# Rescheduling of mask, row-power and weight-splitting work across the GpSimd, ScalarE and VectorE streams in the attention projection loop

A Trainium2 kernel in raw Bass, reviewed for correctness before it was run.

## The reference

~~~python
import numpy as np
import jax
import jax.numpy as jnp
def _softmax(x, axis=-1):
    return jax.nn.softmax(x, axis=axis)
def _gelu(x):
    return jax.nn.gelu(x, approximate=True)
def _silu(x):
    return jax.nn.silu(x)
def _sigmoid(x):
    return jax.nn.sigmoid(x)
def _layernorm(x, axis=-1, eps=1e-05):
    m = jnp.mean(x, axis=axis, keepdims=True)
    v = jnp.var(x, axis=axis, keepdims=True)
    return (x - m) / jnp.sqrt(v + eps)
def _scatter_add(tgt, idx, src, axis=0):
    return tgt.at[idx].add(src)
def _segment_sum(src, seg, n):
    return jax.ops.segment_sum(src, seg, n)
kernel_name = 'mk_cond_resid_d4_seqx_r4_cccbc9'
def setup_inputs(seed: int=0):
    np.random.seed(seed)
    _w = jnp.asarray
    def _rec_inputs():
        import jax
        import jax.numpy as jnp
        _rk = jax.random.key(seed)
        x = 8.748e-05 + 1 * jax.random.normal(jax.random.fold_in(_rk, 1), (4, 512, 512), jnp.float32)
        _lenS = 512 - jax.random.randint(jax.random.fold_in(_rk, 7), (4,), 0, max(1, 512 // 4) + 1, jnp.int32)
        _lenS2 = 512 - jax.random.randint(jax.random.fold_in(_rk, 8), (4,), 0, max(1, 512 // 4) + 1, jnp.int32)
        fside_BxSx1_0 = -0.00499425 + 1.0058 * jax.random.normal(jax.random.fold_in(_rk, 11), (4, 512, 1), jnp.float32)
        cond_2048 = 0.00513981 + 1.0024 * jax.random.normal(jax.random.fold_in(_rk, 12), (4, 512), jnp.float32)
        return (x, fside_BxSx1_0, cond_2048)
    x, fside_BxSx1_0, cond_2048 = _rec_inputs()
    def _L0_cond_setup():
        import jax, jax.numpy as jnp
        import numpy as np
        G, N, K = (16, 512, 5120)
        key = jax.random.key(seed)
        k1, k2, k3 = jax.random.split(key, 3)
        return {'emb_s': jax.random.normal(k1, (G, N, 1), dtype=jnp.float32), 'emb_t': jax.random.normal(k2, (G, 1, N), dtype=jnp.float32), 'attention_weights': jax.random.normal(k3, (G, N, N), dtype=jnp.float32), 'k': K}
    _L0_cond_all = _L0_cond_setup()
    _L0_cond_in = {k: v for k, v in _L0_cond_all.items() if k in ()}
    del _L0_cond_all
    def _L1_cond_setup():
        import jax, jax.numpy as jnp
        import numpy as np
        HEADS = 16
        EPS = 1e-06
        def _rms_norm(x, g):
            xf = x.astype(jnp.float32)
            y = xf * jax.lax.rsqrt(jnp.mean(xf * xf, axis=-1, keepdims=True) + EPS)
            return y.astype(x.dtype) * g
        key = jax.random.key(seed)
        ks = jax.random.split(key, 6)
        b, n, dim, emb_dim = (4, 512, 512, 512)
        d_head = dim // HEADS
        return {'x': jax.random.normal(ks[0], (b, n, dim), jnp.float32), 'emb': jax.random.normal(ks[1], (b, 1, emb_dim), jnp.float32), 'W_emb': jax.random.normal(ks[2], (emb_dim, 2 * dim), jnp.float32) * emb_dim ** (-0.5), 'b_emb': jnp.zeros((2 * dim,), jnp.float32), 'g_norm': jnp.ones((dim,), jnp.float32), 'W_qkv': jax.random.normal(ks[3], (dim, 3 * dim), jnp.float32) * dim ** (-0.5), 'g_q': jnp.ones((d_head,), jnp.float32), 'g_k': jnp.ones((d_head,), jnp.float32), 'W_out': jax.random.normal(ks[4], (dim, dim), jnp.float32) * dim ** (-0.5)}
    _L1_cond_all = _L1_cond_setup()
    _L1_cond_in = {k: v for k, v in _L1_cond_all.items() if k in ('W_emb', 'b_emb', 'g_norm', 'W_qkv', 'g_q', 'g_k', 'W_out')}
    del _L1_cond_all
    def _L2_cond_setup():
        import jax, jax.numpy as jnp
        import numpy as np
        B, T, D = (16, 128, 512)
        key = jax.random.key(seed)
        k0, k1, k2, k3 = jax.random.split(key, 4)
        scale = 1.0 / np.sqrt(D)
        return {'initial_state': jax.random.normal(k0, (B, D), jnp.float32), 'inputs': jax.random.normal(k1, (B, T, D), jnp.float32), 'W_ih': jax.random.normal(k2, (D, 3 * D), jnp.float32) * scale, 'W_hh': jax.random.normal(k3, (D, 3 * D), jnp.float32) * scale, 'b_ih': jnp.zeros((3 * D,), jnp.float32), 'b_hh': jnp.zeros((3 * D,), jnp.float32)}
    _L2_cond_all = _L2_cond_setup()
    _L2_cond_in = {k: v for k, v in _L2_cond_all.items() if k in ('W_ih', 'W_hh', 'b_ih', 'b_hh')}
    del _L2_cond_all
    def _L3_cond_setup():
        import jax, jax.numpy as jnp
        import numpy as np
        N, C, L_IN, L_OUT = (32, 64, 512, 512)
        key = jax.random.key(seed)
        k1, k2 = jax.random.split(key)
        inp = jax.random.normal(k1, (N, C, L_IN), dtype=jnp.float32)
        grid = jax.random.uniform(k2, (N, L_OUT), dtype=jnp.float32) * 2.0 - 1.0
        return {'input': inp, 'grid': grid, 'padding_mode': 1, 'align_corners': 1}
    _L3_cond_all = _L3_cond_setup()
    _L3_cond_in = {k: v for k, v in _L3_cond_all.items() if k in ()}
    del _L3_cond_all
    return {'x': x, 'fside_BxSx1_0': fside_BxSx1_0, 'cond_2048': cond_2048, 'L1_cond_W_emb': _L1_cond_in['W_emb'], 'L1_cond_b_emb': _L1_cond_in['b_emb'], 'L1_cond_g_norm': _L1_cond_in['g_norm'], 'L1_cond_W_qkv': _L1_cond_in['W_qkv'], 'L1_cond_g_q': _L1_cond_in['g_q'], 'L1_cond_g_k': _L1_cond_in['g_k'], 'L1_cond_W_out': _L1_cond_in['W_out'], 'L2_cond_W_ih': _L2_cond_in['W_ih'], 'L2_cond_W_hh': _L2_cond_in['W_hh'], 'L2_cond_b_ih': _L2_cond_in['b_ih'], 'L2_cond_b_hh': _L2_cond_in['b_hh']}
def reference(x, fside_BxSx1_0, cond_2048, L1_cond_W_emb, L1_cond_b_emb, L1_cond_g_norm, L1_cond_W_qkv, L1_cond_g_q, L1_cond_g_k, L1_cond_W_out, L2_cond_W_ih, L2_cond_W_hh, L2_cond_b_ih, L2_cond_b_hh):
    import jax
    import jax.numpy as jnp
    def _L0_cond_ref(emb_s, emb_t, attention_weights, k):
        import jax, jax.numpy as jnp
        import numpy as np
        G, N, K = (16, 512, 5120)
        g, n = (emb_s.shape[0], emb_s.shape[1])
        adj = emb_s * emb_t
        att = jax.nn.softmax(attention_weights, axis=-1) * (1.0 / np.sqrt(n).astype(np.float32))
        adj = adj * att
        diag = jnp.arange(n)
        adj = adj.at[:, diag, diag].set(-jnp.inf)
        flat = adj.reshape(g, n * n)
        _, idx = jax.lax.top_k(flat, k)
        rows = jnp.arange(g)[:, None]
        out = jnp.zeros((g, n * n), dtype=adj.dtype).at[rows, idx].set(1.0)
        return out.reshape(g, n, n)
    def _L1_cond_ref(x, emb, W_emb, b_emb, g_norm, W_qkv, g_q, g_k, W_out):
        import jax, jax.numpy as jnp
        import numpy as np
        HEADS = 16
        EPS = 1e-06
        def _rms_norm(x, g):
            xf = x.astype(jnp.float32)
            y = xf * jax.lax.rsqrt(jnp.mean(xf * xf, axis=-1, keepdims=True) + EPS)
            return y.astype(x.dtype) * g
        b, n, dim = x.shape
        h = HEADS
        d = dim // h
        scale_shift = emb @ W_emb + b_emb
        scale, shift = jnp.split(scale_shift, 2, axis=-1)
        xn = _rms_norm(x, g_norm) * (1.0 + scale) + shift
        qkv = xn @ W_qkv
        qkv = qkv.reshape(b, n, 3, h, d)
        q, k, v = jnp.moveaxis(qkv, 2, 0)
        q = jnp.swapaxes(q, 1, 2)
        k = jnp.swapaxes(k, 1, 2)
        v = jnp.swapaxes(v, 1, 2)
        q = _rms_norm(q, g_q)
        k = _rms_norm(k, g_k)
        logits = jnp.einsum('bhqd,bhkd->bhqk', q, k) * d ** (-0.5)
        attn = jax.nn.softmax(logits, axis=-1)
        o = jnp.einsum('bhqk,bhkd->bhqd', attn, v)
        o = jnp.swapaxes(o, 1, 2).reshape(b, n, dim)
        return o + o @ W_out
    def _L2_cond_ref(initial_state, inputs, W_ih, W_hh, b_ih, b_hh):
        import jax, jax.numpy as jnp
        import numpy as np
        B, T, D = (16, 128, 512)
        def cell(h, x):
            gi = x @ W_ih + b_ih
            gh = h @ W_hh + b_hh
            i_r, i_z, i_n = jnp.split(gi, 3, axis=-1)
            h_r, h_z, h_n = jnp.split(gh, 3, axis=-1)
            r = jax.nn.sigmoid(i_r + h_r)
            z = jax.nn.sigmoid(i_z + h_z)
            n = jnp.tanh(i_n + r * h_n)
            h_new = (1.0 - z) * n + z * h
            return (h_new, h_new)
        xs = jnp.swapaxes(inputs, 0, 1)
        _, hs = jax.lax.scan(cell, initial_state, xs)
        return jnp.swapaxes(hs, 0, 1)
    def _L3_cond_ref(input, grid, padding_mode, align_corners):
        import jax, jax.numpy as jnp
        import numpy as np
        N, C, L_IN, L_OUT = (32, 64, 512, 512)
        L = input.shape[2]
        if align_corners:
            ix = (grid + 1.0) * 0.5 * (L - 1)
        else:
            ix = ((grid + 1.0) * L - 1.0) * 0.5
        x0 = jnp.floor(ix)
        w1 = ix - x0
        w0 = 1.0 - w1
        i0 = x0.astype(jnp.int32)
        i1 = i0 + 1
        i0c = jnp.clip(i0, 0, L - 1)
        i1c = jnp.clip(i1, 0, L - 1)
        v0 = jnp.take_along_axis(input, i0c[:, None, :], axis=2)
        v1 = jnp.take_along_axis(input, i1c[:, None, :], axis=2)
        if padding_mode:
            return w0[:, None, :] * v0 + w1[:, None, :] * v1
        else:
            m0 = ((i0 >= 0) & (i0 < L)).astype(input.dtype)
            m1 = ((i1 >= 0) & (i1 < L)).astype(input.dtype)
            return (w0 * m0)[:, None, :] * v0 + (w1 * m1)[:, None, :] * v1
    x = x + _L0_cond_ref(fside_BxSx1_0, cond_2048[:, None, :], x, 5120)
    x = x + _L1_cond_ref(x, cond_2048[:, None, :], L1_cond_W_emb, L1_cond_b_emb, L1_cond_g_norm, L1_cond_W_qkv, L1_cond_g_q, L1_cond_g_k, L1_cond_W_out)
    x = x + _L2_cond_ref(cond_2048, x, L2_cond_W_ih, L2_cond_W_hh, L2_cond_b_ih, L2_cond_b_hh)
    x = x + _L3_cond_ref(x, cond_2048, 1, 1)
    return x
_drawn_inputs = setup_inputs
def setup_inputs(seed=0):
    import zlib
    import numpy as np
    out = dict(_drawn_inputs(seed))
    spreads = {'L1_cond_b_emb': (0.0, 0.1),
     'L1_cond_g_norm': (1.0, 0.2),
     'L1_cond_g_q': (1.0, 0.6),
     'L1_cond_g_k': (1.0, 0.6),
     'L2_cond_b_ih': (0.0, 0.314),
     'L2_cond_b_hh': (0.0, 0.461)}
    factors = {}
    for name, (base, spread) in spreads.items():
        noise = np.random.default_rng([zlib.crc32(name.encode()), seed]).standard_normal(out[name].shape)
        drawn = base * np.exp(spread * noise) if base else spread * noise
        out[name] = jnp.asarray(drawn.astype(out[name].dtype))
    for name, factor in factors.items():
        out[name] = (out[name] * factor).astype(out[name].dtype)
    return out
~~~

## The kernel before

This version passed the check below.

Parts that the change does not touch are left out, as marked.

~~~python
from contextlib import ExitStack
import itertools
import concourse.bass as bass
from concourse import mybir
from concourse.alu_op_type import AluOpType as ALU
FP32 = mybir.dt.float32
FP16 = mybir.dt.float16
INT32 = mybir.dt.int32
INT16 = mybir.dt.int16
UINT16 = mybir.dt.uint16
ACT = mybir.ActivationFunctionType
AX = mybir.AxisListType
P = 128
B, S, D = 4, 512, 512
NT = S // P
NC = D // P
TOPK = 5120
HEADS = 16
DH = D // HEADS
HPG = P // DH
QK = 2 * HEADS
GATES = 3
EPS = 1e-6
LOWEST = -3.0e38
N_VALUES = S * D
PER = NT * D
HIGH_BITS, LOW_BITS = 15, 16
VECTORS = (("cond", 0, B * NC), ("fside", 16, B * NT), ("b_emb", 32, 2 * NC), ("g_norm", 40, NC),
           ("b_ih", 44, 3 * NC), ("b_hh", 56, 3 * NC))
VEC_ROWS = 68
FIRST_HIGH = B
FIRST_ABOVE = FIRST_HIGH + B * HIGH_BITS
FIRST_LOW = FIRST_ABOVE + B
COUNTS = FIRST_LOW + B * LOW_BITS
UNITS = [(g, t, pair) for g in range(NC) for t in range(NT) for pair in range(2)]
AHEAD = 2
TURNS = 2 * NT
LONG = 64
LENGTHS = [32, 32] + [LONG] * ((S - 64) // LONG)
STARTS = [sum(LENGTHS[:q]) for q in range(len(LENGTHS))]
CHUNKS = len(LENGTHS)
CHUNK_AT = [(q, ss) for q, length in enumerate(LENGTHS) for ss in range(length)]
HALF_ROW = D // 2
ROW_GROUPS = 2
COPIES = 5
SEMAPHORES = """
# ... lines 47 to 84 left out
def side_table():
    table, number = {}, 12
    for s, groups, pace in side_plan():
        queue = []
        for group in groups:
            queue += [(group, number, i) for i in range(16 if group[0] == "gates" else NC)]
            number += 1
        for at in range(0, len(queue), pace):
# ... lines 93 to 96 left out
SIDE = side_table()
BANK_USE = [("gates", 0, j) for j in range(12)] + [group for _, groups, _ in side_plan() for group in groups]
def side_done(s):
    return [(group, number % 2) for group, number, part in SIDE.get(s, ()) if part[-1] == (15 if group[0] == "gates" else NC - 1)]
FREE = [st for st in range(2 * LONG) if st >= LONG and not side_done(st)]
PLACE_STEPS = {st: i for i, st in enumerate(range(44, 44 + 3 * B))}
HAT_STEPS = {st: i for i, st in enumerate(FREE[:2 * B * NC])}
SPLITS = {8 + c: (2, c) for c in range(NC)}
# ... lines 105 to 113 left out
ADDS = add_table()
def side_taken(s, bank_use):
    kind, *args = BANK_USE[bank_use]
    return ("gates_in", 12 * args[0] + args[1] + 1) if kind == "gates" else ("rows_out", args[0] + 1)
class Kernel:
    def __init__(self, nc, ctx, args):
# ... lines 120 to 122 left out
        self.sem = {n: ctx.enter_context(nc.semaphore(n)) for n in SEMAPHORES}
        self.psum = ctx.enter_context(nc.psum_tensor("psum", [P, 8, 512], FP32))
# ... lines 125 to 127 left out
        self.regions = {n: ctx.enter_context(nc.sbuf_tensor(f"region_{n}", [P, int(k * 256)], FP32))
                        for n, k in kib.items()}
        self.layout()
    def view(self, region, at_kib, dtype, *shape):
# ... lines 132 to 139 left out
        sizes = {f"d{i}": s for i, s in enumerate(shape[1:], 1)}
        return flat.rearrange(f"p ({names}) -> p {names}", **sizes) if len(shape) > 1 else flat
    def small(self, name, *shape, dtype=FP32):
        return self.ctx.enter_context(self.nc.sbuf_tensor(name, [P, *shape], dtype))
    def bank(self, i, *shape, at=0):
# ... lines 145 to 149 left out
        flat = self.banks[i][:, at:at + n]
        return flat.rearrange(f"p ({names}) -> p {names}", **sizes) if len(shape) > 1 else flat
    def layout(self):
        view, small = self.view, self.small
# ... lines 154 to 276 left out
R_BANK, Z_BANK, N_BANK, SIDE_BANK = (0, 3), (1, 4), (2, 5), (6, 7)
# ... lines 278 to 311 left out
def pool_program(e, k):
    s = k.sem
    e.memset(k.ident[:], 0.0).then_inc(s["const"], 1)
    e.memset(k.ident16[:], 0.0).then_inc(s["const"], 1)
    e.memset(k.ones[:], 1.0).then_inc(s["const"], 1)
    e.memset(k.ones16[:], 1.0).then_inc(s["const"], 1)
    e.memset(k.zero[:], 0.0).then_inc(s["const"], 1)
    e.wait_ge(s["const"], 5)
    for m in (k.ident, k.ident16):
        e.affine_select(out=m[:], in_=m[:], compare_op=ALU.not_equal, fill=1.0, base=0, pattern=[[-1, P]],
                        channel_multiplier=1).then_inc(s["const"], 1)
    e.affine_select(out=k.before[:], in_=k.ones[:], compare_op=ALU.is_gt, fill=0.0, base=0, pattern=[[1, P]],
                    channel_multiplier=-1).then_inc(s["const"], 1)
    e.iota(k.feature[:], [[P, NC]], base=0, channel_multiplier=1, allow_small_or_imprecise_dtypes=True).then_inc(s["const"], 1)
    e.wait_ge(s["prepared"], 3)
    e.partition_all_reduce(k.absmax[:], k.most[:], P, bass.bass_isa.ReduceOp.max).then_inc(s["absmax"], 1)
    for b in range(B):
        for t in range(NT):
            e.wait_ge(s["weighted"], 6 * b + 3 + t)
            e.affine_select(out=k.v[:, b, t, t * P:(t + 1) * P], in_=k.v[:, b, t, t * P:(t + 1) * P], compare_op=ALU.not_equal,
                            fill=LOWEST, base=0, pattern=[[-1, P]], channel_multiplier=1).then_inc(s["diagonal"], 1)
    pool_mask(e, k, 0, range(NT))
    for b in range(B):
        for t in range(NT):
            pool_keys(e, k, b, t)
            if t == 0 and b == B - 1:
                e.wait_ge(s["hh_most"], NC + 1)
                e.partition_all_reduce(k.hh[0][:], k.hh_chunk_most[:, NC:], P, bass.bass_isa.ReduceOp.max).then_inc(s["absmax"], 1)
            if b + 1 < B:
                pool_mask(e, k, b + 1, MASK_TILES[t])
            if t == 0 and b:
                pool_out_adds(e, k, b - 1)
            if t and b == B - 1:
                for c in WEIGHT_CHUNKS[t]:
                    pool_keep_weights(e, k, c)
        for g in range(NC):
            e.wait_ge(s["inv_weight"], NC * b + g + 1)
            e.wait_ge(s["stack_turned"], 2 * TURNS * (b + 1))
            if b:
                e.wait_ge(s["w_out"], NC * b)
                e.wait_ge(s["plus_o"], NC * b)
            e.tensor_copy(k.oT[:, g].rearrange("p (t h d) -> p t h d", t=NT, h=HPG),
                          k.inv_weight[:].unsqueeze(3).broadcast_to([P, NT, HPG, DH])).then_inc(s["inv_spread"], 1)
            if b == B - 1:
                if g == 0:
                    e.wait_ge(s["ih_most"], NC + 1)
                    e.partition_all_reduce(k.ih[0][:], k.ih_chunk_most[:, NC:], P, bass.bass_isa.ReduceOp.max).then_inc(s["absmax"], 1)
                    e.wait_ge(s["ih_scale"], 5)
                    e.wait_ge(s["projected"], 3 * NT * B)
                for n in IH_PIECES[g]:
                    pool_split_ih(e, k, n)
    pool_out_adds(e, k, B - 1)
    pool_gru(e, k)
IH_PIECES = (range(3), range(3, 8), range(8, 12), ())
def pool_split_ih(e, k, n):
    s = k.sem
    c, g = divmod(n, GATES)
    cols = slice(g * D, (g + 1) * D)
    w = k.w_ih[:, c, cols]
    e.tensor_tensor(w, w, k.ih[2][:].broadcast_to([P, D]), ALU.mult).then_inc(s["ih_parts"], 1)
    e.wait_ge(s["ih_parts"], 3 * n + 1)
    e.tensor_copy(k.w_ih16[:, 0, c, cols], w).then_inc(s["ih_parts"], 1)
    e.wait_ge(s["ih_parts"], 3 * n + 2)
    e.tensor_tensor(k.w_ih16[:, 1, c, cols], w, k.w_ih16[:, 0, c, cols], ALU.subtract).then_inc(s["ih_parts"], 1)
WEIGHT_CHUNKS = ((), (), (0, 1), (2, 3))
MASK_TILES = ((), (0, 1, 2), (3,), ())
def pool_mask(e, k, b, tiles):
    s = k.sem
    for t in tiles:
        e.wait_ge(s["taken"], 4 * b + t + 1)
        e.wait_ge(s["prefix"], 2 * (4 * b + t) + 1)
        e.tensor_tensor(k.x[:, b, t], k.x[:, b, t], k.eq[:, t], ALU.add).then_inc(s["masked"], 1)
def pool_keep_weights(e, k, c):
    s = k.sem
    e.wait_ge(s["w_low"], c + 1)
    e.tensor_copy(k.w16[:, c, 1].rearrange("p a n -> p (a n)"), k.w_kept[:, c]).then_inc(s["w_kept"], 1)
def pool_keys(e, k, b, t):
    s = k.sem
    n = NT * b + t
    e.wait_ge(s["qk_normed"], n + 1)
    if n == 0:
        e.wait_ge(s["prepared"], 10)
    e.tensor_tensor(k.qk[:, t, HEADS:], k.qk[:, t, HEADS:], k.gain[:].unsqueeze(1).broadcast_to([P, HEADS, DH]),
                    ALU.mult).then_inc(s["keys_gained"], 1)
def pool_out_adds(e, k, b):
    s = k.sem
    e.wait_ge(s["out_cols"], NC * (b + 1))
    e.wait_ge(s["x_cols"], NC * (b + 1))
    for m in range(NC):
        e.tensor_tensor(k.xT[:, m, b], k.xT[:, m, b], k.oT[:, m], ALU.add).then_inc(s["plus_o"], 1)
def pool_gru(e, k):
    s = k.sem
    for half in range(2):
        e.memset(k.mix[half][:], 1.0).then_inc(s["gru_ready"], 1)
        e.memset(k.give[half][:], 0.0).then_inc(s["gru_ready"], 1)
    e.wait_ge(s["gru_ready"], 4)
    e.wait_ge(s["prepared"], 9)
    for half in range(2):
        e.tensor_copy(k.give[half][:, :, :, 1], k.h_scale[:].unsqueeze(2).broadcast_to([P, 2, B])).then_inc(s["gru_ready"], 1)
        e.memset(k.mix[half][:, :, :, 0], 0.0).then_inc(s["gru_ready"], 1)
    e.wait_ge(s["x_most"], NC * B + 1)
    e.partition_all_reduce(k.xs[0][:], k.x_most_all[:], P, bass.bass_isa.ReduceOp.max).then_inc(s["absmax"], 1)
    for st in range(S):
        for half in range(2):
            pool_minus(e, k, st, half)
            pool_state(e, k, st, half)
        if HAT_STEPS.get(st, 0) % 2 == 1:
            pool_hat(e, k, HAT_STEPS[st] // 2)
def pool_hat(e, k, n):
    s = k.sem
    b, c = divmod(n, NC)
    mine = k.sampling[:, b, c, c * P:(c + 1) * P]
    e.wait_ge(s["hat"], 2 * n + 2)
    e.tensor_tensor(mine, mine, k.ident[:], ALU.add).then_inc(s["sampling"], 1)
def pool_minus(e, k, st, half):
    s = k.sem
    h = "AB"[half]
    e.wait_ge(s[f"line{h}"], st + 1)
    e.tensor_scalar(k.line[half][:, :, :, 1], k.line[half][:, :, :, 2], -1.0, None, ALU.mult).then_inc(s[f"minus{h}"], 1)
def pool_state(e, k, st, half):
    s = k.sem
    h = "AB"[half]
    e.wait_ge(s[f"line{h}"], st + 1)
    e.tensor_copy(k.state[:, st + 1, 2 * half:2 * half + 2], k.line[half][:, :, :, 2]).then_inc(s[f"state{h}"], 1)
def act_program(e, k):
    s = k.sem
    rows = {"cond": k.d_cond.rearrange("b (k p) -> (b k) p", p=P), "fside": k.d_fside.rearrange("b (t p) o -> (b t) (p o)", p=P),
            "b_emb": k.d_b_emb.rearrange("(k p) -> k p", p=P), "g_norm": k.d_g_norm.rearrange("(k p) -> k p", p=P),
            "b_ih": k.d_b_ih.rearrange("(k p) -> k p", p=P), "b_hh": k.d_b_hh.rearrange("(k p) -> k p", p=P)}
    for name, at, n in VECTORS:
        e.dma_start(k.vec_rows[at:at + n], rows[name]).then_inc(s["side_in"], 16)
# ... lines 443 to 484 left out
def act_way(e, k, n):
# ... lines 486 to 494 left out
    if kind == "above":
        e.activation(k.low_shift[:, col], count, ACT.Identity, bias=k.shift[:, col]).then_inc(s["signed"], 1)
        return
    shift = k.shift if kind == "high" else k.low_shift
    if n == FIRST_LOW:
        e.wait_ge(s["signed"], FIRST_LOW - FIRST_HIGH)
    e.activation(k.way[:, col], count, ACT.Sign, bias=shift[:, col]).then_inc(s["signed"], 1)
def act_bound(e, k, n):
# ... lines 503 to 507 left out
    e.wait_ge(s["signed"], n - FIRST_HIGH + 1)
    old = k.ones[:, 0:1] if kind == "low" and i == 0 else k.bound[:, col]
    e.activation(k.bound[:, col], old, ACT.Identity, scale=2.0, bias=k.way[:, col]).then_inc(s["bound"], 1)
def act_high_weights(e, k, c):
# ... lines 512 to 526 left out
    e.activation(k.row_rms[:, b], k.row_rms[:, b], ACT.Sqrt).then_inc(s["row_root"], 1)
def act_columns(e, k, b):
    s = k.sem
    if b == 0:
        e.wait_ge(s["prepared"], 15)
    else:
        e.wait_ge(s["pv"], 2 * NC * b)
    for c in range(NC):
        e.wait_ge(s["normed_turned"], NC * b + c + 1)
        e.activation(k.xnT[:, c], k.bank(2 + c % 2, S), ACT.Identity, scale=k.col_scale[:, c, b:b + 1],
                     bias=k.col_shift[:, c, b:b + 1]).then_inc(s["x_normed"], 1)
def act_take_projected(e, k, b, t):
    s = k.sem
    n = NT * b + t
    if n:
        e.wait_ge(s["head_power"], 3 * n - 2)
    for i in range(2):
        bank = 3 * (t % 2) + i
        e.wait_ge(s["projected"], 3 * n + i + 1)
        e.activation(k.sq_qk[:, i * HEADS:(i + 1) * HEADS], k.bank(bank, HEADS, DH), ACT.Square).then_inc(s["qk_square"], 1)
        e.activation(k.qk[:, t, i * HEADS:(i + 1) * HEADS], k.bank(bank, HEADS, DH), ACT.Copy).then_inc(s["qk_rows"], 1)
    e.wait_ge(s["head_power"], 3 * n + 2)
    e.activation(k.head_power[:, t], k.head_power[:, t], ACT.Sqrt).then_inc(s["head_root"], 1)
def act_stack(e, k, b, t, i):
    s = k.sem
    n = NT * b + t
    stack = k.stacks_of[b][i]
    src = k.qk[:, t, i * HEADS:(i + 1) * HEADS].unsqueeze(2).broadcast_to([P, HEADS, 2, DH])
    hi = stack[:, :, 0:2] if i == 0 else stack[:, :, 0:4:2]
    e.wait_ge(s[("qk_normed", "keys_gained")[i]], n + 1)
    if n:
        e.wait_ge(s["stack_turned"], 2 * (2 * (n - 1) + i) + 2)
    e.activation(hi, src, ACT.Copy).then_inc(s["stack_high"], 1)
def act_turn_stack(e, k, b, t, i):
    s = k.sem
    to = k.banks[6][:].bitcast(FP16).rearrange("p (h n) -> p h n", h=8)
    e.wait_ge(s["stack_turned"], 2 * (TURNS * b + 2 * t + i) + 1)
    if t == i == 0:
        e.wait_ge(s["x_cols"], NC * (b + 1))
    e.activation((k.qT, k.kT)[i][:, 0:8, t * P:(t + 1) * P], to, ACT.Copy).then_inc(s["heads_act"], 1)
def act_exponentials(e, k, b, n):
    s = k.sem
    g, t, pair = UNITS[n]
    col = t * HEADS + g * HPG + 2 * pair
    u = len(UNITS) * b + n
    if n == 0 and b:
        e.wait_ge(s["inv_weight"], NC * b)
    e.wait_ge(s["neg_top"], 3 * u + 3)
    if n >= 2:
        e.wait_ge(s["probs_turned"], 2 * (u - 2) + 2)
    for i in range(2):
        h = g * HPG + 2 * pair + i
        e.activation(k.probs[b][:, 2 * pair + i], k.bank(2 * pair + i, S), ACT.Exp, scale=k.logit_scale[:],
                     bias=k.neg_top[:, col + i:col + i + 1], accum_out=k.weight[:, t, h:h + 1]).then_inc(s["exp"], 1)
def act_divide(e, k, b, g):
    s = k.sem
    e.wait_ge(s["inv_turned"], NC * b + g + 1)
    e.activation(k.oT[:, g], k.bank(7, S), ACT.Copy).then_inc(s["inv_cols"], 1)
def act_attention(e, k, b):
    s = k.sem
    act_take_projected(e, k, b, 0)
    for t in range(1, NT):
        if t > 1:
            act_turn_stack(e, k, b, t - 2, 1)
        act_stack(e, k, b, t - 1, 0)
        act_turn_stack(e, k, b, t - 1, 0)
        act_stack(e, k, b, t - 1, 1)
        act_take_projected(e, k, b, t)
        if b == B - 1:
            for c in WEIGHT_CHUNKS[t]:
                act_high_weights(e, k, c)
        elif t == NT - 1:
            act_row_powers(e, k, b + 1)
    act_turn_stack(e, k, b, NT - 2, 1)
    act_stack(e, k, b, NT - 1, 0)
    act_stack(e, k, b, NT - 1, 1)
    if b + 1 < B:
        act_row_roots(e, k, b + 1)
    act_turn_stack(e, k, b, NT - 1, 0)
    act_turn_stack(e, k, b, NT - 1, 1)
    for n in range(AHEAD):
        act_exponentials(e, k, b, n)
    for n, (g, t, pair) in enumerate(UNITS):
        u = len(UNITS) * b + n
        if n > 4 and n % 8 == 4:
            act_divide(e, k, b, g - 1)
        e.wait_ge(s["probs_turned"], 2 * u + 1)
        if n % 8 == 0 and n:
            e.wait_ge(s["pv"], 2 * (NC * b + g - 1) + 1)
        if n % 8 == 4 and n > 4:
            e.wait_ge(s["pv"], 2 * (NC * b + g))
        e.activation(k.probT[:, 2 * pair, :, t * P:(t + 1) * P], k.bank(4, NT, P), ACT.Copy).then_inc(s["probs_act"], 1)
        if n + AHEAD < len(UNITS):
            act_exponentials(e, k, b, n + AHEAD)
    act_divide(e, k, b, NC - 1)
    if b + 1 < B:
        act_columns(e, k, b + 1)
def act_register(e, name, source):
    r = e.alloc_register(name)
    e.reg_load(r, source[0:1, 0:1].bitcast(INT32))
    return r
def act_put(e, k, st, half):
    s = k.sem
    h = "AB"[half]
    q, ss = CHUNK_AT[st]
    if ss == 0 and half == 0:
        e.wait_ge(s["gates_in"], 12 * (q + 1))
    if st:
        e.wait_ge(s[f"nline{h}"], st)
    to = k.psum[:, 3 * half:3 * half + 3, :8 * B].rearrange("p g (c b q) -> p g c b q", c=2, b=B)[:, :, :, :, 3]
    given = k.gates_in[q][:, 6 * half:6 * half + 6, :, ss].rearrange("p (g c) b -> p g c b", g=GATES)
    e.activation(to, given, ACT.Copy).then_inc(s[f"put{h}"], 1)
def parts_of(k, q, part, c):
    return k.x_parts[:, q % 2, part, c, :B * LENGTHS[q]]
def act_split_inputs(e, k, q, c, x_scale):
    s = k.sem
    source = k.xT[:, c, :, STARTS[q]:STARTS[q] + LENGTHS[q]]
    high = parts_of(k, q, 0, c).rearrange("p (b s) -> p b s", b=B)
    if q > 2 and c == 0:
        e.wait_ge(s["gates_in_sum"], 12 * (q - 1))
    e.activation(high, source, ACT.Copy, scale=x_scale).then_inc(s["x_high"], 1)
def act_take_gates(e, k, q, j, bank, scale):
    s = k.sem
    m, g, ch = j // 6, j % 6 // 2, j % 2
    e.wait_ge(s["gates_in_sum"], 12 * q + j + 1)
    if q > 2 and j == 0:
        for h in "AB":
            e.wait_ge(s[f"put{h}"], STARTS[q - 1])
    e.activation(k.gates_in[q][:, j], k.bank(bank, B, LENGTHS[q]), ACT.Identity, scale=scale,
                 bias=k.bias_in[:, m, g, ch:ch + 1]).then_inc(s["gates_in"], 1)
def act_take_rows(e, k, i, bank):
    s = k.sem
    group, part = divmod(i, ROW_GROUPS)
    slot = group % 4
    e.wait_ge(s["rows_sum"], i + 1)
    if group >= 4 and part == 0:
        e.wait_ge(s[f"out{slot}"], 16 * (group // 4))
    e.activation(k.rows_out[:, slot, part * HALF_ROW:(part + 1) * HALF_ROW], k.bank(bank, HALF_ROW), ACT.Copy).then_inc(s["rows_out"], 1)
def act_hat(e, k, i):
# ... lines 666 to 668 left out
    if second:
# ... lines 670 to 672 left out
        e.activation(k.sampling[:, b, c], k.away[:, n % 2], ACT.Relu, scale=-1.0, bias=k.ones[:, 0:1]).then_inc(s["hat"], 1)
    else:
        e.wait_ge(s["grid"], 2 * B + b + 1)
        if n > 1:
            e.wait_ge(s["hat"], 2 * n - 2)
        e.activation(k.away[:, n % 2], k.place[:, b], ACT.Abs, scale=-1.0, bias=k.feature[:, c:c + 1]).then_inc(s["hat"], 1)
def act_gru(e, k):
# ... lines 680 to 696 left out
    for st in range(S):
# ... lines 698 to 707 left out
        for (kind, *args), parity in side_done(st):
            if kind == "gates":
                act_take_gates(e, k, *args, SIDE_BANK[parity], gates_scale)
            else:
                act_take_rows(e, k, *args, SIDE_BANK[parity])
        if st in SPLITS:
# ... lines 714 to 731 left out
def dve_program(e, k):
# ... lines 733 to 753 left out
    dve_mask_quota(e, k, 0)
    dve_mask_taken(e, k, 0, range(NT))
    dve_scales(e, k)
    dve_row_rms(e, k, 0)
# ... lines 758 to 861 left out
def dve_mask(e, k, n):
# ... lines 863 to 866 left out
    if kind == "sign":
        e.wait_ge(s["keys_act"], n + 1)
        e.tensor_scalar(mask, k.keys[:, b], 1.0, -0.5, ALU.mult, ALU.is_ge).then_inc(s["mask_made"], 1)
    elif kind == "high":
        if i:
            e.wait_ge(s["bound"], bounds_before(n - B) + 1)
        e.tensor_scalar(mask, k.keys[:, b], 2.0 ** -(HIGH_BITS - 1 - i), k.bound[:, col], ALU.mult, ALU.is_ge).then_inc(s["mask_made"], 1)
    elif kind == "above":
        e.wait_ge(s["bound"], bounds_before(n - B) + 1)
        e.tensor_scalar(k.above[:, col], k.bound[:, col], 0.5, 0.5, ALU.mult, ALU.add).then_inc(s["highs"], 1)
# ... lines 877 to 880 left out
        e.scalar_tensor_tensor(k.lows[:, b], k.keys[:, b], k.high[:, col], k.uhalves[b][:, :, 0],
                               ALU.is_equal, ALU.mult).then_inc(s["lows"], 1)
    elif i == 0:
        e.wait_ge(s["lows"], b + 1)
        e.wait_ge(s["mask_summed"], n - B + 1)
        e.tensor_scalar(mask, k.lows[:, b], 2.0 ** -LOW_BITS, 0.5, ALU.mult, ALU.is_ge).then_inc(s["mask_made"], 1)
    else:
        e.wait_ge(s["bound"], bounds_before(n - B) + 1)
        e.tensor_scalar(mask, k.lows[:, b], 2.0 ** -(LOW_BITS - 1 - i), k.bound[:, col], ALU.mult, ALU.is_ge).then_inc(s["mask_made"], 1)
# ... lines 890 to 920 left out
def dve_mask_quota(e, k, b):
    s = k.sem
    e.wait_ge(s["places"], b + 1)
    e.tensor_scalar(k.quota[:, b], k.bank(6, B, NT)[:, b], -1.0, float(TOPK), ALU.mult, ALU.add).then_inc(s["quota"], 1)
def dve_mask_taken(e, k, b, tiles):
    s = k.sem
    e.wait_ge(s["quota"], 7 * b + 8)
# ... lines 928 to 939 left out
def dve_columns(e, k, b):
    s = k.sem
    e.wait_ge(s["row_rms"], 2 * b + 2)
    if b:
        e.wait_ge(s["pv"], 2 * NC * b)
    else:
        e.wait_ge(s["gt_sign"], B)
    for t in range(NT):
# ... lines 948 to 973 left out
def dve_stack(e, k, b, t, i):
    s = k.sem
    n = NT * b + t
    stack = k.stacks_of[b][i]
    hi = stack[:, :, 0:2] if i == 0 else stack[:, :, 0:4:2]
    lo = stack[:, :, 2:4] if i == 0 else stack[:, :, 1:4:2]
    e.wait_ge(s["stack_high"], 2 * n + i + 1)
    if i:
        e.wait_ge(s["keys_gained"], n + 1)
    for slot in range(2):
        e.tensor_tensor(lo[:, :, slot], k.qk[:, t, i * HEADS:(i + 1) * HEADS], hi[:, :, slot],
                        ALU.subtract).then_inc(s["stack_low"], 1)
def dve_turn_stack(e, k, b, t, i):
    s = k.sem
    to = k.banks[7][:].bitcast(FP16).rearrange("p (h n) -> p h n", h=8)
    e.wait_ge(s["stack_turned"], 2 * (TURNS * b + 2 * t + i) + 2)
    e.tensor_copy((k.qT, k.kT)[i][:, 8:16, t * P:(t + 1) * P], to).then_inc(s["heads_dve"], 1)
def dve_out_most(e, k, b, m):
    s = k.sem
    n = NC * b + m
    e.wait_ge(s["plus_w_out"], n + 1)
    e.tensor_reduce(k.x_most[:, n:n + 1], k.xT[:, m, b], AX.X, ALU.max, apply_absolute_value=True).then_inc(s["x_most"], 1)
def dve_out_adds(e, k, b, ms):
    s = k.sem
    for m in ms:
        n = NC * b + m
        e.wait_ge(s["w_out"], n + 1)
        e.wait_ge(s["plus_o"], n + 1)
        e.tensor_tensor(k.xT[:, m, b], k.xT[:, m, b], k.bank(m, S), ALU.add).then_inc(s["plus_w_out"], 1)
def dve_maxima(e, k, b, n):
    s = k.sem
    g, t, pair = UNITS[n]
    col = t * HEADS + g * HPG + 2 * pair
    u = len(UNITS) * b + n
    if n == 0 and b:
        e.wait_ge(s["exp"], 2 * u)
    for i in range(2):
        e.wait_ge(s["scores"], 2 * u + i + 1)
        e.tensor_reduce(k.top[:, col + i:col + i + 1], k.bank(2 * pair + i, S), AX.X, ALU.max).then_inc(s["neg_top"], 1)
    e.wait_ge(s["neg_top"], 3 * u + 2)
    e.tensor_scalar(k.neg_top[:, col:col + 2], k.top[:, col:col + 2], k.minus_logit_scale[:], None, ALU.mult).then_inc(s["neg_top"], 1)
def dve_divide(e, k, b, g):
    s = k.sem
    n = NC * b + g
    e.wait_ge(s["pv"], 2 * n + 2)
    e.wait_ge(s["inv_cols"], n + 1)
    e.tensor_tensor(k.oT[:, g], k.bank(6, S), k.oT[:, g], ALU.mult).then_inc(s["out_cols"], 1)
def dve_weight_job(e, k, job):
    s = k.sem
    if job < NC:
        if job == 0:
            e.wait_ge(s["w_ih_in"], 16)
        e.tensor_reduce(k.ih_chunk_most[:, job:job + 1], k.w_ih[:, job], AX.X, ALU.max, apply_absolute_value=True).then_inc(s["ih_most"], 1)
    elif job == NC:
        e.wait_ge(s["ih_most"], NC)
        e.tensor_reduce(k.ih_chunk_most[:, NC:], k.ih_chunk_most[:, :NC], AX.X, ALU.max).then_inc(s["ih_most"], 1)
        dve_scale_of(e, k, k.ih, "ih_scale", 3)
def dve_scale_of(e, k, tiles, name, reduced):
    s = k.sem
    absmax, power, scale, unscale = tiles
    e.wait_ge(s["absmax"], reduced)
    e.tensor_scalar(absmax[:], absmax[:], 2.0 ** -60, None, ALU.max).then_inc(s[name], 1)
    e.wait_ge(s[name], 1)
    e.tensor_scalar(power[:].bitcast(INT32), absmax[:].bitcast(INT32), 0x7F800000, None, ALU.bitwise_and).then_inc(s[name], 1)
    e.wait_ge(s[name], 2)
    e.reciprocal(scale[:], power[:]).then_inc(s[name], 1)
    e.tensor_scalar(unscale[:], power[:], 2.0 ** -13, None, ALU.mult).then_inc(s[name], 1)
    e.wait_ge(s[name], 3)
    e.tensor_scalar(scale[:], scale[:], 2.0 ** 13, None, ALU.mult).then_inc(s[name], 1)
def dve_while_act_stacks(e, k, b, t):
    if b + 1 < B:
        if t == 1:
            dve_mask_quota(e, k, b + 1)
            dve_mask_prefix(e, k, b + 1, (1,))
        else:
            dve_mask_taken(e, k, b + 1, (0,) if t == 2 else (3,))
    elif t == 1:
        dve_hh_most(e, k, 2)
def dve_while_keys_stack(e, k, b, t):
    if b + 1 < B:
        if t == 1:
            dve_mask_prefix(e, k, b + 1, (2,))
        elif t == 2:
            dve_mask_taken(e, k, b + 1, (1,))
    elif t == 1:
        dve_hh_most(e, k, 3)
def dve_before_projected(e, k, b, t):
    if b + 1 < B:
        if t == 1:
            dve_mask_prefix(e, k, b + 1, (3,))
        elif t == 2:
            dve_mask_taken(e, k, b + 1, (2,))
    elif t == 1:
        dve_hh_all(e, k)
    elif t == 2:
        dve_hh_scale(e, k)
def dve_attention(e, k, b):
    s = k.sem
    if b + 1 < B:
        dve_mask_equal(e, k, b + 1)
        dve_mask_prefix(e, k, b + 1, (0,))
    else:
        dve_hh_most(e, k, 0)
        dve_hh_most(e, k, 1)
    dve_take_projected(e, k, b, 0)
    for t in range(1, NT):
        if t > 1:
            dve_turn_stack(e, k, b, t - 2, 1)
        dve_norm_heads(e, k, b, t - 1)
        dve_while_act_stacks(e, k, b, t)
        dve_stack(e, k, b, t - 1, 0)
        dve_turn_stack(e, k, b, t - 1, 0)
        dve_while_keys_stack(e, k, b, t)
        dve_stack(e, k, b, t - 1, 1)
        dve_before_projected(e, k, b, t)
        dve_take_projected(e, k, b, t)
        if b == B - 1:
            for c in WEIGHT_CHUNKS[t]:
                dve_low_weights(e, k, c)
    dve_turn_stack(e, k, b, NT - 2, 1)
    dve_norm_heads(e, k, b, NT - 1)
    if b + 1 < B:
        dve_row_rms(e, k, b + 1)
    dve_stack(e, k, b, NT - 1, 0)
    dve_stack(e, k, b, NT - 1, 1)
    if b + 1 < B:
        dve_row_inverse(e, k, b + 1)
    if b:
        dve_out_adds(e, k, b - 1, (0, 1))
    dve_turn_stack(e, k, b, NT - 1, 0)
    dve_turn_stack(e, k, b, NT - 1, 1)
    if b:
        dve_out_adds(e, k, b - 1, (2,))
        dve_out_most(e, k, b - 1, 0)
        dve_out_most(e, k, b - 1, 1)
        dve_out_adds(e, k, b - 1, (3,))
    for n in range(AHEAD):
        dve_maxima(e, k, b, n)
    for n, (g, t, pair) in enumerate(UNITS):
        u = len(UNITS) * b + n
        if n + AHEAD < len(UNITS):
            dve_maxima(e, k, b, n + AHEAD)
        if n > 4 and n % 8 == 4:
            dve_divide(e, k, b, g - 1)
        e.wait_ge(s["probs_turned"], 2 * u + 2)
        if n % 8 == 0 and n:
            e.wait_ge(s["pv"], 2 * (NC * b + g - 1) + 1)
        if n % 8 == 4 and n > 4:
            e.wait_ge(s["pv"], 2 * (NC * b + g))
        e.tensor_copy(k.probT[:, 2 * pair + 1, :, t * P:(t + 1) * P], k.bank(5, NT, P)).then_inc(s["probs_dve"], 1)
        if n % 8 == 7:
            e.wait_ge(s["exp"], 2 * u + 2)
            spread = NC * b + g
            if spread:
                e.wait_ge(s["inv_spread"], spread)
            e.reciprocal(k.inv_weight[:], k.weight[:, :, g * HPG:(g + 1) * HPG]).then_inc(s["inv_weight"], 1)
        if b and n in (9, 17):
# ... lines 1131 to 1134 left out
    if b + 1 < B:
        dve_columns(e, k, b + 1)
    else:
        for m in range(NC):
            dve_out_adds(e, k, b, (m,))
# ... lines 1140 to 1146 left out
def dve_place(e, k, i):
# ... lines 1148 to 1154 left out
    if r == 0:
        e.tensor_scalar(place, place, 1.0, 0.5, ALU.add, ALU.mult).then_inc(s["grid"], 1)
    elif r == 1:
        e.tensor_scalar(place, place, float(D - 1), float(D - 1), ALU.mult, ALU.min).then_inc(s["grid"], 1)
    else:
        e.tensor_scalar(place, place, 0.0, None, ALU.max).then_inc(s["grid"], 1)
def dve_add_states(e, k, tile, b, c):
# ... lines 1162 to 1299 left out
PAIRS_AHEAD = 10
# ... lines 1301 to 1327 left out
def pe_places(e, k, b):
# ... lines 1329 to 1331 left out
    if b == 0:
        e.wait_ge(s["bound"], B * (HIGH_BITS + LOW_BITS))
    elif b > 1:
        e.wait_ge(s["out_cols"], NC * (b - 1))
    e.matmul(places[:, b], k.before[:], k.n_eq[:, b], start=True, stop=False)
    e.wait_ge(s["quota"], 7 * b + 7)
    e.matmul(places[:, b], k.ones[:], k.earlier[:, b], start=False, stop=True).then_inc(s["places"], 1)
def pe_columns(e, k, b):
# ... lines 1340 to 1343 left out
    for c in range(NC):
        raw, nrm = k.bank(c % 2, S), k.bank(2 + c % 2, S)
        if c >= 2:
            e.wait_ge(s["x_cols"], NC * b + c - 1)
        elif b:
            e.wait_ge(s["exp"], 2 * len(UNITS) * b)
        for t in range(NT):
# ... lines 1351 to 1358 left out
def pe_project(e, k, b, t, outputs):
    s = k.sem
    n = NT * b + t
    for i in outputs:
        bank = 3 * (t % 2) + i
        if t == 0:
            e.wait_ge(s["x_normed"], NC * (b + 1))
            e.wait_ge(s["x_cols"], NC * (b + 1))
            if b == 0 and i == 0:
                e.wait_ge(s["w_qkv_in"], 16)
        elif t == 1:
            if b and i:
                e.wait_ge(s[("probs_act", "probs_dve")[i - 1]], len(UNITS) * b)
        elif i < 2:
            e.wait_ge(s["qk_rows"], 2 * (n - 2) + i + 1)
        else:
            e.wait_ge(s["values"], n - 1)
        for c in range(NC):
# ... lines 1377 to 1379 left out
def pe_turn_stack(e, k, b, t, i):
# ... lines 1381 to 1384 left out
    for half in range(2):
# ... lines 1386 to 1388 left out
        if t or i:
            e.wait_ge(s[("heads_act", "heads_dve")[half]], n)
        elif b:
            e.wait_ge(s[("out_cols", "inv_cols")[half]], NC * b)
        for h in range(8):
            made = e.transpose(to[:, h], stack[:, half * 8 + h].rearrange("p a d -> p (a d)"), k.ident16[:])
        made.then_inc(s["stack_turned"], 1)
def pe_out_matmuls(e, k, b, ms):
# ... lines 1397 to 1400 left out
    for m in ms:
        if b < B - 1:
            n = NT * (b + 1)
            if m < 2:
                e.wait_ge(s["qk_rows"], 2 * (n + 2) + m + 1)
            elif m == 2:
                e.wait_ge(s["values"], n + 3)
            else:
                e.wait_ge(s["qk_rows"], 2 * (n + 3) + 1)
        elif m == 0:
            e.wait_ge(s["exp"], 2 * len(UNITS) * B)
        for c in range(NC):
            made = e.matmul(k.bank(m, S), k.w_out[:, c, m * P:(m + 1) * P], k.oT[:, c], start=(c == 0), stop=(c == NC - 1))
        made.then_inc(s["w_out"], 1)
def pe_scores(e, k, b, n):
# ... lines 1416 to 1421 left out
    for i in range(2):
        h = g * HPG + 2 * pair + i
        if n >= 2:
            e.wait_ge(s["exp"], 2 * (u - 2) + i + 1)
        elif b:
            e.wait_ge(s["plus_w_out"], NC * (b - 1) + 2 * pair + i + 1)
        elif n == 0:
            e.wait_ge(s["qk_rows"], 2 * NT)
            e.wait_ge(s["values"], NT)
        e.matmul(k.bank(2 * pair + i, S), k.qT[:, h, t * P:(t + 1) * P], k.kT[:, h], start=True, stop=True).then_inc(s["scores"], 1)
def pe_turn(e, k, b, n):
# ... lines 1433 to 1435 left out
    for i in range(2):
        slot, bank = 2 * pair + i, 4 + i
        e.wait_ge(s["exp"], 2 * u + i + 1)
        if n:
            e.wait_ge(s[("probs_act", "probs_dve")[i]], u)
        elif i == 0:
            e.wait_ge(s["qk_rows"], 2 * NT * (b + 1))
            e.wait_ge(s["values"], NT * (b + 1))
# ... lines 1444 to 1446 left out
def pe_weighted_values(e, k, b, g, half, kt):
# ... lines 1448 to 1450 left out
    if kt == 0:
        e.wait_ge(s["probs_act"], u)
        e.wait_ge(s["probs_dve"], u)
        if half == 0:
            if g:
                e.wait_ge(s["out_cols"], NC * b + g)
            else:
                e.wait_ge(s["heads_act"], TURNS * (b + 1))
    for i in range(HPG):
# ... lines 1460 to 1464 left out
def pe_divide(e, k, b, g):
# ... lines 1466 to 1468 left out
    if g:
        e.wait_ge(s["inv_cols"], n)
    else:
        e.wait_ge(s["heads_dve"], TURNS * (b + 1))
    for t in range(NT):
        made = e.matmul(k.bank(7, S)[:, t * P:(t + 1) * P], k.oT[:, g, t * P:(t + 1) * P], k.ident[:], start=True, stop=True)
    made.then_inc(s["inv_turned"], 1)
def pe_attention(e, k, b):
# ... lines 1477 to 1508 left out
    if b + 1 < B:
        pe_columns(e, k, b + 1)
    else:
        pe_out_matmuls(e, k, b, range(NC))
GRU_UNITS = "AAr AAz AAn ABr BAr BAz BAn BBr ABz BBz ABn BBn".split()
# ... lines 1514 to 1540 left out
def pe_side_bank(e, k, number):
    s = k.sem
    if number >= 2:
        name, value = side_taken(s, number - 2)
        e.wait_ge(s[name], value)
    elif number == 0:
        e.wait_ge(s["out_cols"], NC * B)
    else:
        e.wait_ge(s["inv_cols"], NC * B)
def pe_row_products(e, k, i, products, number):
# ... lines 1551 to 1563 left out
def pe_gru(e, k):
# ... lines 1565 to 1569 left out
    for st in range(S):
        now = st % 2
        started, ready = set(), set()
        for u in GRU_UNITS:
# ... lines 1574 to 1576 left out
            if read not in ready:
                ready.add(read)
                if st == 0:
                    e.wait_ge(s["gru_first"], 18)
                    e.wait_ge(s["w_kept"], NC)
                    e.wait_ge(s["w_low"], NC)
                else:
                    e.wait_ge(s[f"low{u[0]}"], st)
            first = (h, g) not in started
            if first:
                started.add((h, g))
                if g == "r":
                    e.wait_ge(s[f"put{h}"], st + 1)
                elif st:
                    e.wait_ge(s[{"z": f"zsum{h}", "n": f"nline{h}"}[g]], st)
                elif g == "n":
                    e.wait_ge(s["gru_first"], 9)
            for ch in range(2):
# ... lines 1595 to 1601 left out
        for (kind, *args), number, products in SIDE.get(st, ()):
            if kind == "gates":
                pe_gate_products(e, k, *args, products, number)
            else:
                pe_row_products(e, k, *args, products, number)
def build(nc, *args):
# ... lines 1608 to 1615 left out
_INS = ["x", "fside_BxSx1_0", "cond_2048", "L1_cond_W_emb", "L1_cond_b_emb", "L1_cond_g_norm", "L1_cond_W_qkv", "L1_cond_g_q",
        "L1_cond_g_k", "L1_cond_W_out", "L2_cond_W_ih", "L2_cond_W_hh", "L2_cond_b_ih", "L2_cond_b_hh"]
def kernel(**inputs):
# ... lines 1619 to 1624 left out
    for name in _INS:
        a = _np.ascontiguousarray(inputs[name])
        arrays[f"in_{name}_dram"] = a
        args.append(nc.dram_tensor(f"in_{name}_dram", a.shape, _mybir.dt.from_np(a.dtype), kind="ExternalInput").ap())
    out = nc.dram_tensor("out_dram", (B, S, D), FP32, kind="ExternalOutput").ap()
# ... lines 1630 to 1633 left out
~~~

## The change

The change moves the next batch's top-k mask work earlier, into the gaps of the current batch's projection loop. VectorE finishes tiles 2 and 3 of the taken mask together at `t == 2`, and GpSimd adds all four mask tiles to `x` right after the second tile's keys. ScalarE then runs its side work, the next batch's row powers or the last batch's high weight halves, straight after the query stack is issued, where it would otherwise wait for the PE to turn that stack.

~~~diff
--- before.py
+++ after.py
@@ -373,9 +373,9 @@
     e.tensor_copy(k.w_ih16[:, 0, c, cols], w).then_inc(s["ih_parts"], 1)
     e.wait_ge(s["ih_parts"], 3 * n + 2)
     e.tensor_tensor(k.w_ih16[:, 1, c, cols], w, k.w_ih16[:, 0, c, cols], ALU.subtract).then_inc(s["ih_parts"], 1)
 WEIGHT_CHUNKS = ((), (), (0, 1), (2, 3))
-MASK_TILES = ((), (0, 1, 2), (3,), ())
+MASK_TILES = ((), range(NT), (), ())
 def pool_mask(e, k, b, tiles):
     s = k.sem
     for t in tiles:
         e.wait_ge(s["taken"], 4 * b + t + 1)
@@ -588,16 +588,16 @@
     for t in range(1, NT):
         if t > 1:
             act_turn_stack(e, k, b, t - 2, 1)
         act_stack(e, k, b, t - 1, 0)
-        act_turn_stack(e, k, b, t - 1, 0)
-        act_stack(e, k, b, t - 1, 1)
-        act_take_projected(e, k, b, t)
         if b == B - 1:
             for c in WEIGHT_CHUNKS[t]:
                 act_high_weights(e, k, c)
         elif t == NT - 1:
             act_row_powers(e, k, b + 1)
+        act_turn_stack(e, k, b, t - 1, 0)
+        act_stack(e, k, b, t - 1, 1)
+        act_take_projected(e, k, b, t)
     act_turn_stack(e, k, b, NT - 2, 1)
     act_stack(e, k, b, NT - 1, 0)
     act_stack(e, k, b, NT - 1, 1)
     if b + 1 < B:
@@ -1044,10 +1044,10 @@
     if b + 1 < B:
         if t == 1:
             dve_mask_quota(e, k, b + 1)
             dve_mask_prefix(e, k, b + 1, (1,))
-        else:
-            dve_mask_taken(e, k, b + 1, (0,) if t == 2 else (3,))
+        elif t == 2:
+            dve_mask_taken(e, k, b + 1, (0,))
     elif t == 1:
         dve_hh_most(e, k, 2)
 def dve_while_keys_stack(e, k, b, t):
     if b + 1 < B:
@@ -1061,9 +1061,9 @@
     if b + 1 < B:
         if t == 1:
             dve_mask_prefix(e, k, b + 1, (3,))
         elif t == 2:
-            dve_mask_taken(e, k, b + 1, (2,))
+            dve_mask_taken(e, k, b + 1, (2, 3))
     elif t == 1:
         dve_hh_all(e, k)
     elif t == 2:
         dve_hh_scale(e, k)
~~~

## The check

The check is the build for the chip, then a run in the instruction-level simulator with its race detector on. The run must end, and the outputs must be finite and agree with the reference within bounds. The ways it can end:

A. it passes
B. a data race: two accesses to the same memory (SBUF, PSUM or DRAM) that nothing orders, a PSUM bank conflict among them
C. a semaphore race: a wait that different increments can meet, or an increment or clear that is not ordered with a wait and can change what the wait sees
D. deadlock or hang: instructions wait on each other for ever, whether the build finds the cycle, the simulator stops, or the run times out
E. NaN or inf turns up in an output or on the way
F. wrong values: finite, but they differ from the reference by more than the check allows
G. a read of memory that was never written or still holds another tile's data, or an access out of bounds
H. the build refuses the kernel: no space, an operand or instruction that the hardware rules do not allow, or a check of the builder such as low-precision accumulation
I. the chip stops the program with an error

## The review, before the run

The streams run independently and meet only at semaphores. A reorder can therefore break a producer/consumer order across engines even when every count stays the same.

**Mask tiles on GpSimd (b = 0..2).** After `pool_keys(b, 1)`, `pool_mask` now waits for `taken` up to `4*(b+1)+4` before `pool_keys(b, 2)`. VectorE makes tile 3 in `dve_before_projected` at `t == 2`. That comes after `dve_stack(b, 1, 1)`, which needs `keys_gained >= 4b+2`, and `pool_keys(b, 1)` has already given that. It comes before `dve_stack(b, 2, 1)`, which needs `4b+3`. There is no cycle. Tiles still go 0, 1, 2, 3, so the `taken` and `masked` counts are unchanged. The quota and `prefix` of tile 3 are issued at `t == 1`, ahead of the moved call. Safe.

**Row powers on ScalarE (b = 0..2, t = 3).** The call now follows `act_stack(b, 2, 0)`, which waits for `qk_normed >= 4b+3`. VectorE reaches that only after `taken` (2, 3). The four mask adds then need nothing more from ScalarE, so a wait on `masked` would be met. The function's body is not shown. If its scratch is `sq_qk`, the following `act_take_projected(b, 3)` overwrites it with no wait on the row powers. That leaves a smaller race risk.

**High weights on ScalarE (b = 3).** This place deserves the least trust. `WEIGHT_CHUNKS[2] = (0, 1)`, so at `t == 2` ScalarE now runs:

1. `act_turn_stack(3, 0, 1)`
2. `act_stack(3, 1, 0)`
3. `act_high_weights(0)` and `act_high_weights(1)`
4. `act_turn_stack(3, 1, 0)`
5. `act_stack(3, 1, 1)`
6. `act_take_projected(3, 2)`

The fp16 high half needs the scale in `k.hh`. The parallel input-weight path waits with `e.wait_ge(s["ih_scale"], 5)`, and the hidden body very probably waits for `hh_scale` in the same way. The only visible producer is `dve_hh_scale`, called from `dve_before_projected` at `t == 2`.

VectorE at `t == 2` runs, between `dve_turn_stack(3, 0, 1)` and the low weights:

1. `dve_norm_heads(1)`
2. `dve_stack(1, 0)`
3. `dve_turn_stack(1, 0)`
4. `dve_stack(1, 1)`
5. `dve_hh_scale`
6. `dve_take_projected(2)`

For that fourth step n = 4*3+1 = 13, so `e.wait_ge(s["stack_high"], 2 * n + i + 1)` asks for 28. `act_stack(3, 1, 0)` brings the count to 27. The 28th increment belongs to `act_stack(3, 1, 1)`, which now sits behind the high weights.

ScalarE would wait for `hh_scale`, VectorE for `stack_high` 28, and each holds what the other needs. The Trainium skill's page "Debugging Trainium Hangs" lists an unsatisfiable set of semaphore waits first among causes of hangs.

No earlier scale rescues it. `dve_scale_of` for `hh` must follow the second `absmax`. GpSimd makes that in batch 3 after `hh_most` reaches 5, and `dve_hh_all` supplies the fifth at `t == 1`. The value could be ready in time, but the scale instructions still stand behind `dve_stack(3, 1, 1)`.

The old order was sound. `act_stack(3, 1, 1)` came first, and `act_take_projected(3, 2)` waits for `head_power` 3*14+2 = 44, which VectorE gives after `dve_hh_scale`.

If the hidden body has no `hh_scale` wait and leaned on that `head_power` wait, the same move becomes an unordered read of the scale.

**Other checks.** The turn that VectorE awaits, `stack_turned >= 54`, needs `heads_act >= 26`. `act_turn_stack(3, 0, 1)` has already given that, so VectorE does reach the wait for 28. The chunks at `t == 3` would be harmless, since the scale would exist by then. Shapes, dtypes, banks, numerics and allocations are unchanged.

Chances: A 8%, B 8%, C 1%, D 80%, E 0.5%, F 1%, G 1%, H 0.4%, I 0.1%.

Forecast: D

## The result

The version deadlocked.

~~~text
DeadlockException: Deadlock detected!
simulate(): machine quiescent with 14 timeline(s) still parked — deadlock:
  core 0 I-5776: parked on SemWait { wait: SyncWait { sync_type: semaphore, id: 167, ant_name: Some("stack_low"), wait_mode: sem_ge_imm, wait_value: Some(56), wait_reg: None }, receive_overhead_ns: 12 }
  core 0 I-63571: parked on SemWait { wait: SyncWait { sync_type: semaphore, id: 166, ant_name: Some("stack_high"), wait_mode: sem_ge_imm, wait_value: Some(28), wait_reg: None }, receive_overhead_ns: 11 }
  core 0 I-82356: parked on SemWait { wait: SyncWait { sync_type: semaphore, id: 129, ant_name: Some("hh_scale"), wait_mode: sem_ge_imm, wait_value: Some(5), wait_reg: None }, receive_overhead_ns: 8 }
  core 0 I-82357: parked on DeviceAcquire { device: Engine { engine: Activation, component: WAIT_STAGE }, role: OTHER, parts: DeviceParts { mask: 65535, mode: 0 } }
  core 0 I-82359: parked on DeviceAcquire { device: Engine { engine: Activation, component: WAIT_STAGE }, role: OTHER, parts: DeviceParts { mask: 65535, mode: 0 } }
  core 0 I-82361: parked on DeviceAcquire { device: Engine { engine: Activation, component: WAIT_STAGE }, role: OTHER, parts: DeviceParts { mask: 65535, mode: 0 } }
  core 0 I-91458: parked on SemWait { wait: SyncWait { sync_type: semaphore, id: 164, ant_name: Some("qk_normed"), wait_mode: sem_ge_imm, wait_value: Some(15), wait_reg: None }, receive_overhead_ns: 35 }
  core 0 I-91460: parked on DeviceAcquire { device: Engine { engine: Pool, component: WAIT_STAGE }, role: OTHER, parts: DeviceParts { mask: 65535, mode: 0 } }
  core 0 I-91462: parked on DeviceAcquire { device: Engine { engine: Pool, component: WAIT_STAGE }, role: OTHER, parts: DeviceParts { mask: 65535, mode: 0 } }
  core 0 I-91464: parked on DeviceAcquire { device: Engine { engine: Pool, component: WAIT_STAGE }, role: OTHER, parts: DeviceParts { mask: 65535, mode: 0 } }
  core 0 I-91466: parked on DeviceAcquire { device: Engine { engine: Pool, component: WAIT_STAGE }, role: OTHER, parts: DeviceParts { mask: 65535, mode: 0 } }
  core 0 I-91468: parked on DeviceAcquire { device: Engine { engine: Pool, component: WAIT_STAGE }, role: OTHER, parts: DeviceParts { mask: 65535, mode: 0 } }
  core 0 I-91471: parked on DeviceAcquire { device: Engine { engine: Pool, component: WAIT_STAGE }, role: OTHER, parts: DeviceParts { mask: 65535, mode: 0 } }
  core 0 I-95716: parked on SemWait { wait: SyncWait { sync_type: semaphore, id: 168, ant_name: Some("stack_turned"), wait_mode: sem_ge_imm, wait_value: Some(64), wait_reg: None }, receive_overhead_ns: 0 }
[cut]
~~~

## The repair

A later version passed the same check. Against the failing version:

~~~diff
--- before.py
+++ after.py
@@ -1043,36 +1043,36 @@
 def dve_while_act_stacks(e, k, b, t):
     if b + 1 < B:
         if t == 1:
             dve_mask_quota(e, k, b + 1)
             dve_mask_prefix(e, k, b + 1, (1,))
         elif t == 2:
             dve_mask_taken(e, k, b + 1, (0,))
     elif t == 1:
         dve_hh_most(e, k, 2)
+    elif t == 2:
+        dve_hh_scale(e, k)
 def dve_while_keys_stack(e, k, b, t):
     if b + 1 < B:
         if t == 1:
             dve_mask_prefix(e, k, b + 1, (2,))
         elif t == 2:
             dve_mask_taken(e, k, b + 1, (1,))
     elif t == 1:
         dve_hh_most(e, k, 3)
 def dve_before_projected(e, k, b, t):
     if b + 1 < B:
         if t == 1:
             dve_mask_prefix(e, k, b + 1, (3,))
         elif t == 2:
             dve_mask_taken(e, k, b + 1, (2, 3))
     elif t == 1:
         dve_hh_all(e, k)
-    elif t == 2:
-        dve_hh_scale(e, k)
 def dve_attention(e, k, b):
     s = k.sem
     if b + 1 < B:
         dve_mask_equal(e, k, b + 1)
         dve_mask_prefix(e, k, b + 1, (0,))
     else:
         dve_hh_most(e, k, 0)
         dve_hh_most(e, k, 1)
     dve_take_projected(e, k, b, 0)
~~~

## Which parts matter

Each of these was run through the same check:

- only the part of the repair at lines 1052 to 1052 (from `def dve_while_keys_stack(e, k, b, t):`) of the failing version: failed with a data race ("RaceCondition: Single-core race (core 0) / READ(hh_absmax) without proper synchronization with prior op WRITE(hh_absmax) which is DVE instruction #922, but this READ is only synchronized with DVE instructions through #918. / Prior Instruction I-63589 : DVE TensorScalarPtr wait:S[absmax]>=2 out=[dt.float32@hh_absmax_set:[[1, 128], [1, 1]]] in=[dt.float32@hh_absmax_set:[[1, 128], [1, 1]], 0.0000000000000000008673617379884035] op0=AluOpType.max reverse0=False op1=AluOpType.bypass reverse1=False apply_transpose=False is_tensor_scalar_addr=False is_scalar_ten")
- only the part of the repair at lines 1068 to 1069 (from `elif t == 2:`) of the failing version: deadlocked, as before

## Why

**The fault.** The cycle lies in batch 3, loop trip `t == 2`, where `WEIGHT_CHUNKS[2]` is `(0, 1)`. The change moved the block with `act_high_weights(e, k, c)` from after `act_take_projected(e, k, b, t)` to directly after `act_stack(e, k, b, t - 1, 0)`.

ScalarE's stream there is now:

1. `act_turn_stack(3, 0, 1)`
2. `act_stack(3, 1, 0)`
3. `act_high_weights` for chunks 0 and 1
4. `act_turn_stack(3, 1, 0)`
5. `act_stack(3, 1, 1)`

VectorE's stream, after `dve_turn_stack(3, 0, 1)`, is:

1. `dve_norm_heads(3, 1)`
2. `dve_stack(3, 1, 0)`
3. `dve_turn_stack(3, 1, 0)`
4. `dve_stack(3, 1, 1)`
5. `dve_hh_scale`, from `dve_before_projected`

The high weights wait for `hh_scale` at 5 (I-82356). That is all five increments of `dve_scale_of`, VectorE's step 5. VectorE stops at step 4: with n = 4*3+1 = 13 and i = 1, `e.wait_ge(s["stack_high"], 2 * n + i + 1)` asks for 28 (I-63571). ScalarE's step 2 gives the 27th increment, and the 28th is its step 5, behind the wait for `hh_scale`. ScalarE and VectorE hold each other.

**The other parked instructions.**

- `stack_low` at 56 is two increments for each of 28 `dve_stack` calls, so it is waiting for the call that VectorE cannot pass. PE is the likely waiter, but the body of `pe_turn_stack` is left out.
- `qk_normed` at 15 is GpSimd's `pool_keys(3, 2)`, since n+1 = 14+1. It needs `dve_norm_heads(3, 2)`, which VectorE issues on trip 3.
- The `DeviceAcquire` lines are work queued behind ScalarE and GpSimd.

**The repair.** It has two edits, and both are needed.

The added call in `dve_while_act_stacks` puts `dve_hh_scale` ahead of `dve_stack(3, 1, 0)`. The scale then depends on nothing that follows ScalarE's high weights. Its own wait, `absmax` at 2, comes from GpSimd after `pool_keys(3, 0)`, once `hh_most` reaches 5 from `dve_hh_all` on trip 1. This removes the cycle; it does not hide it.

Removing the old call stops the scale from being computed twice. With only the first edit, the run failed with a race on `hh_absmax`. By the second call `hh_scale` already stands at 8, so `e.wait_ge(s[name], 1)` passes at once and orders nothing between writing `absmax` and reading it.

The tool's numbers fit if waits are not counted. The write is #922, and the five instructions before it are the two of `dve_stack(3, 1, 0)`, the turn, and the two of `dve_stack(3, 1, 1)`. That makes #918 the last of `dve_stack(3, 1, 0)`, which the turn's wait covers if PE's turn waits for `stack_low`, in the body left out.

With only the removal, nothing shown calls `dve_hh_scale`, and the run deadlocked.

**Not involved.** The `MASK_TILES` change, the `taken` regrouping `(2, 3)` and the move of `act_row_powers` are all kept in the version that passed.

**Not settled.** Which stream holds I-95716 (`stack_turned` at 64) is not shown. GpSimd has a wait with that value, and so has VectorE in `dve_turn_stack(3, 3, 1)`, but both are parked earlier. Putting the high weights back after `act_take_projected` should also break the cycle (not run).

## On a chip

It would hang on a chip too: the cycle is in the kernel's own waits, and the Trainium skill's page "TensorE: Matmul & The Clock Gate" gives ScalarE and VectorE strict first-in, first-out queues, so neither can step past its blocked instruction. The page "Debugging Trainium Hangs" lists an unsatisfiable set of semaphore waits as a cause of hangs, ending in an execution timeout. No chip run is shown.

## The review in hindsight

The review forecast D and named the cycle that the tool then printed. The deciding step was to write both streams of batch 3, `t == 2` in order and count the wait: "The 28th increment belongs to `act_stack(3, 1, 1)`, which now sits behind the high weights." I-63571 is parked on exactly that value.

The other half of the cycle rested on a line that is left out, the `hh_scale` wait inside `act_high_weights`. The review inferred it from the `ih_scale` wait at 5 in the input-weight path, said that it was inferred, and stated what would follow without it. I-82356 confirmed it, with the same value, 5.

The review also checked that VectorE really reaches the wait for 28, by showing that the turn at `stack_turned` 54 can be met. That step shows where VectorE stops. The cycle does not depend on it, since `dve_hh_scale` stands behind the wait for 28 in any case.

Its smaller suspicion, a race on scratch in the moved row powers, could not be closed from the lines shown. The later version keeps that move and passed.

## What to carry to other kernels

When work that waits on another engine is moved earlier in one stream, list what the move now places behind that wait. Then check whether the engine that must meet the wait needs any of it first, using actual semaphore values for the trip concerned, including branches that run only in the last batch.
When the producer is moved to match, remove the old call as well. A repeated sequence guarded by absolute semaphore values finds its waits already met, and the run with both calls left in ended in a data race.
